# A change to a kernel

A Trainium2 kernel in raw Bass. Each change is traced through the code before it is run; then its result is given, and at the end why.

## The inputs

From the reference program:

~~~python
kernel_name = 'mk_sandwich_d1_jaxref_r8_a56e11'
_drawn_inputs = setup_inputs
def setup_inputs(seed: int=0):
    np.random.seed(seed)
    _w = jnp.asarray
    def _L0_attn_setup():
        import jax, jax.numpy as jnp
        import numpy as np
        DIM = 128
        BATCH = 4
        SEQ = 512
        key = jax.random.key(seed)
        ks = jax.random.split(key, 5)
        s = 1.0 / np.sqrt(DIM)
        x = jax.random.normal(ks[0], (BATCH, SEQ, DIM), dtype=jnp.float32)
        W_in = jax.random.uniform(ks[1], (DIM, DIM), jnp.float32, -s, s)
        b_in = jax.random.uniform(ks[2], (DIM,), jnp.float32, -s, s)
        W_out = jax.random.uniform(ks[3], (DIM, DIM), jnp.float32, -s, s)
        b_out = jax.random.uniform(ks[4], (DIM,), jnp.float32, -s, s)
        decay = jnp.float32(0.25)
        mix = jnp.float32(0.5)
        return {'x': x, 'W_in': W_in, 'b_in': b_in, 'W_out': W_out, 'b_out': b_out, 'decay': decay, 'mix': mix}
    _L0_attn_in = _L0_attn_setup()
    def _L0_ffn_setup():
        import jax, jax.numpy as jnp
        import numpy as np
        E = 8
        TOPK = 2
        D = 128
        F = 512
        B, S = (2, 64)
        def _gmm(x, W, expert_onehot):
            return jnp.einsum('te,td,edf->tf', expert_onehot, x, W)
        key = jax.random.key(seed)
        k1, k2, k3, k4, k5 = jax.random.split(key, 5)
        scale_d = 1.0 / np.sqrt(D)
        scale_f = 1.0 / np.sqrt(F)
        return {'inputs': jax.random.normal(k1, (B, S, D), jnp.float32), 'gate_kernel': jax.random.normal(k2, (D, E), jnp.float32) * scale_d, 'w0': jax.random.normal(k3, (E, D, F), jnp.float32) * scale_d, 'w1': jax.random.normal(k4, (E, D, F), jnp.float32) * scale_d, 'wo': jax.random.normal(k5, (E, F, D), jnp.float32) * scale_f}
    _L0_ffn_in = _L0_ffn_setup()
    _d = {'L0_attn_x': _L0_attn_in['x'], 'L0_attn_W_in': _L0_attn_in['W_in'], 'L0_attn_b_in': _L0_attn_in['b_in'], 'L0_attn_W_out': _L0_attn_in['W_out'], 'L0_attn_b_out': _L0_attn_in['b_out'], 'L0_attn_decay': _L0_attn_in['decay'], 'L0_attn_mix': _L0_attn_in['mix'], 'L0_ffn_gate_kernel': _L0_ffn_in['gate_kernel'], 'L0_ffn_w0': _L0_ffn_in['w0'], 'L0_ffn_w1': _L0_ffn_in['w1'], 'L0_ffn_wo': _L0_ffn_in['wo']}
    _x0 = _d['L0_attn_x']
    _d['L0_attn_x'] = jax.random.normal(jax.random.fold_in(jax.random.key(seed), 1), (8, 512, 128), dtype=_x0.dtype)
    del _x0
    return _d
def setup_inputs(seed=0):
    import zlib
    import numpy as np
    out = dict(_drawn_inputs(seed))
    spreads = {}
    factors = {}
    for name, (base, spread) in spreads.items():
        noise = np.random.default_rng([zlib.crc32(name.encode()), seed]).standard_normal(out[name].shape)
        drawn = base * np.exp(spread * noise) if base else spread * noise
        out[name] = jnp.asarray(drawn.astype(out[name].dtype))
    for name, factor in factors.items():
        out[name] = (out[name] * factor).astype(out[name].dtype)
    return out
~~~

## The kernel

This version passes the check below. Parts that the changes do not touch are left out, as marked.

~~~python
from contextlib import ExitStack
import concourse.bass as bass
from concourse import mybir
F32 = mybir.dt.float32
BF16 = mybir.dt.bfloat16
I32 = mybir.dt.int32
U32 = mybir.dt.uint32
ALU = mybir.AluOpType
ACT = mybir.ActivationFunctionType
AX = mybir.AxisListType
P = 128
B, S, D = 8, 512, 128
E, F, K = 8, 512, 2
T = B * S
G = S // P
FC = F // P
EPS = 1e-5
REGION = T + P
ROW = D + 3
TILES = T * K // P + E - 1
SPARE = TILES - T * K // P
# ... lines 22 to 34 left out
RING = 16
Y_SLOTS = 4
ROWS = 3
REST = 6
X_LOADS = 5
PAIRS = 4
ROOT2, ROOT3 = 3, 3
FIRST_IN_SLOTS = 3
WIDE = D + E
RANK_AT, TOTAL_AT, EARLY_AT = G * E, 2 * G * E, 2 * G * E + E
GROUPS = ((0, 2), (2, 4), (4, 6), (6, 7), (7, 8))
SD_GROUPS = ((0, 2), (2, 4), (4, 6), (6, 7), (7, 8))
def sandwich_kernel(nc, x_in, w_in_in, b_in_in, w_out_in, b_out_in, decay_in, mix_in,
                    gate_in, w0_in, w1_in, wo_in, out):
    ctx = ExitStack()
    with ctx:
        def sb(name, shape, dt=F32):
            return ctx.enter_context(nc.sbuf_tensor("sb_" + name, shape, dt))
        def sem(name):
            return ctx.enter_context(nc.semaphore(name))
        def pair(name, shape, dt=F32):
# ... lines 56 to 62 stand in the diff
        w_out_wide = sb("w_out_wide", [P, WIDE])
        gate = sb("gate", [P, E])
# ... lines 65 to 74 left out
        mix = sb("mix", [P, 1])
# ... lines 76 to 92 left out
        stats1, mv1 = ([sb(f"{name}_{n}", [P, G, w]) for n in range(REST)] for name, w in (
            ("stats1", 6), ("mv1", 2)))
        sd1, rs1, nm1 = ([sb(f"{name}_{n}", [P, G]) for n in range(REST)] for name in (
            "sd1", "rs1", "nm1"))
        stats2, stats3 = (pair(f"stats{n}_", [P, G, 6]) for n in (2, 3))
        mv2, mv3 = (pair(f"mv{n}_", [P, G, 2]) for n in (2, 3))
        sd2, sd3 = (pair(f"sd{n}_", [P, G]) for n in (2, 3))
        rs2, rs3 = (pair(f"rs{n}_", [P, G]) for n in (2, 3))
        rest_stats, rest_mv = (sb(n, [P, (B - REST) * G, w]) for n, w in (
            ("rest_stats", 6), ("rest_mv", 2)))
        rest_sd, rest_rs, rest_nm, rest_root = (sb(n, [P, (B - REST) * G]) for n in (
            "rest_sd", "rest_rs", "rest_nm", "rest_root"))
        nm3 = pair("nm3_", [P, G])
        nm2 = sb("nm2", [P, B * G])
        early = sb("early", [P, 12 * S])
# ... lines 108 to 115 stand in the diff
        choice8 = pair("choice8_", [P, G, 8], U32)
        choice_f = pair("choice_f", [P, K, G])
        onehot = pair("onehot", [P, K, G, E], BF16)
        taken = pair("taken", [P, G + 1, E], BF16)
# ... lines 120 to 146 left out
        tile_expert = sb("tile_expert", [P, TILES])
        tile_chunk_i = sb("tile_chunk_i", [P, TILES], I32)
        tile_row_i = sb("tile_row_i", [P, TILES], I32)
# ... lines 150 to 154 left out
        y_weight = pair("y_weight", [P, PAIRS])
        y_pair = pair("y_pair", [P, PAIRS], I32)
        xeT = pair("xeT", [P, P])
# ... lines 158 to 172 left out
        bank = [ctx.enter_context(nc.psum_tensor(f"bank{n}", [P, 512], F32)) for n in range(8)]
        p_l1, p_l2 = bank[1:3]
        p_xeT = bank[0][:, 0:P]
# ... lines 176 to 190 stand in the diff
            at = EARLY_AT + E if b == FIRST_IN_SLOTS else 0
            return p_choice(b)[:, at:at + G * E]
# ... lines 193 to 204 left out
            "gate_sum", "gate_c", "fold_ps", "fold", "bias_split"))
# ... lines 206 to 212 stand in the diff
        rest = {n: sem("rest_" + n) for n in "stats mv sd rs nm root".split()}
# ... lines 214 to 219 left out
        s_rows_in = [sem(f"tile_in{n}") for n in range(RING)]
# ... lines 221 to 226 left out
        def wait(eng, s, value):
            if value > 0:
                eng.wait_ge(s, value)
        def wait_apart(eng, s, value):
            eng.wait_ge(s, value).then_inc(s_apart, 1)
# ... lines 232 to 234 left out
        def first_tile(p):
            return (0, EARLY_TILES)[p] if p < 2 else STEP * (p - 1)
# ... lines 237 to 242 stand in the diff
        def slots():
            for t in range(TILES + 5):
                yield t // STEP, t % STEP, t
        def is_tile(t):
            return 0 <= t < TILES
        def is_batch(b):
            return 0 <= b < B
        def batch_at(t, ahead):
            b, odd = divmod(t + ahead, STEP)
            return b + 1 if odd == 0 and FIRST_IN_SLOTS <= b + 1 < B else None
        block = ctx.enter_context(nc.Block())
        @block.sync
# ... lines 255 to 261 stand in the diff
                    "p (e f) -> p e f", e=E), w.rearrange("e d f -> d e f")
                             ).then_inc(s_w_in[n], 16)
            load_x(0, 0, 1)
            sp.dma_start(gate[:], gate_in).then_inc(s_small, 16)
            load_x(1, 1, 2)
            sp.dma_start(b_rows[:, 0:D], b_out_in.rearrange("(o n) -> o n", o=1).broadcast_to(
                [BIAS_ROWS, D])).then_inc(s_bias_in, 16)
            load_x(2, 2, 3)
            sp.wait_ge(s_small, 16 * 7)
            load_x(3, 3, 4)
            load_x(4, 4, B)
            load_w(0, w0_in)
# ... lines 274 to 282 stand in the diff
                if p == PHASES:
                    sp.wait_ge(a["count"], B)
                    for e in range(E):
                        first = sp.value_load(pad_start_i[0:1, e:e + 1], min_val=e * REGION,
                                              max_val=e * REGION + T)
# ... lines 288 to 293 stand in the diff
                    sp.wait_ge(s_sent[b % ROWS], sent_by(b))
                if p == PHASES:
# ... lines 296 to 303 stand in the diff
            pairs = pair_rows[:].rearrange("(b p n) d -> p b (n d)", b=B, p=P)
            results = out.rearrange("b (j p) d -> p b j d", p=P)
            def load_pairs(g):
                first, end = GROUPS[g]
                sp.dma_start(pairs_of(first, end).rearrange("p (b n) -> p b n", b=end - first),
                             pairs[:, first:end]).then_inc(s_pairs_in[g], 16)
            def load_half(n):
                cols = pair_cols // 2
                first = pairs_in[B - 1][:, n * cols:(n + 1) * cols]
                sp.dma_start(first, pairs[:, B - 1, n * cols:(n + 1) * cols]
                             ).then_inc(s_half_in[n], 16)
# ... lines 315 to 325 stand in the diff
                load_pairs(g)
            wait_sent(OLD_TILES)
            load_pairs(3)
            sp.wait_ge(d["out"], 2)
            write_out(0)
            wait_sent(TILES)
            load_half(0)
            load_half(1)
            sp.wait_ge(s_half_in[1], 16)
            sp.wait_ge(d["out"], 5)
            write_out(3)
            sp.wait_ge(d["out"], 6)
            write_out(1)
            sp.wait_ge(d["out"], 7)
            write_out(2)
            sp.wait_ge(d["out_end"], 1)
            write_half(1)
            sp.wait_ge(d["out_end"], 2)
            write_half(0)
            sp.wait_ge(s_out, 16 * (len(GROUPS) + 1))
        @block.gpsimd
        def _(pool):
# ... lines 348 to 415 left out
            def send_y(t):
                if not is_tile(t):
                    return
                slot, group = t % Y_SLOTS, t // PAIRS
                if t % PAIRS == 0:
                    wait_apart(pool, c["y_pair"], group + 1)
# ... lines 422 to 437 left out
            def one_over_sd(g, first, end):
                pool.wait_ge(d["mv"], end)
                pool.tensor_tensor(
                    sd4[:, first * G:end * G], mv4[:, first * G:end * G, 1],
                    eps[:].broadcast_to([P, (end - first) * G]), ALU.add).then_inc(d["sd"], 1)
# ... lines 443 to 464 left out
        def _(act):
# ... lines 466 to 474 left out
            def root(k, b, mv, sd):
                n = b % len(mv)
                act.wait_ge(a[f"mv{k}"], b + 1)
                act.activation(sd[n][:], mv[n][:, :, 1], ACT.Sqrt,
                               bias=eps[:]).then_inc(a[f"sd{k}"], 1)
            def normalise1(b, first, end):
                if b < REST:
                    rs, nm, at = rs1[b], nm1[b], 0
                else:
                    rs, nm, at = rest_rs, rest_nm, (b - REST) * G
                if first == 0 and b < REST:
                    act.wait_ge(a["nm1"], b + 1)
                elif first == 0:
                    act.wait_ge(rest["nm"], 1)
                for j in range(first, end):
                    last = act.activation(xn1[b % 2][:, j, :], x_tile(b, j), ACT.Identity,
                                          scale=rs[:, at + j:at + j + 1],
                                          bias=nm[:, at + j:at + j + 1])
                if end == G:
                    last.then_inc(a["xn1"], 1)
# ... lines 495 to 505 stand in the diff
                if first == 0:
# ... lines 507 to 512 left out
                for j in range(first, end):
                    last = act.activation(to[:, j, 0:D], x_tile(b, j), ACT.Identity,
                                          scale=rs3[n][:, j:j + 1], bias=nm3[n][:, j:j + 1])
                if end == G:
# ... lines 517 to 522 stand in the diff
                to_norm1, to_shift, to_relu = (
                    [batch_at(t, n) for n in ahead] for ahead in ((22, 21, 20), (18,), (16,)))
                norm3_now, norm3_next = batch_at(t, 10), batch_at(t, 9)
                if part == 0:
# ... lines 527 to 549 left out
            def first_part(t):
                if is_tile(t):
                    act.wait_ge(c["xeT_ps"], t + 1)
                    act.activation(xeT[t % 2][:], p_xeT, ACT.Copy).then_inc(c["xeT"], 1)
# ... lines 554 to 558 left out
            def chunk_of(t):
# ... lines 560 to 566 left out
                chunks[t] = act.value_load(tile_chunk_i[0:1, t:t + 1], min_val=0,
                                           max_val=(E - 1) * FC)
# ... lines 569 to 574 left out
            def take_y(t):
                if is_tile(t):
                    act.wait_ge(c["y_ps"], t + 1)
                    wait(act, s_y_sent[t % Y_SLOTS], 16 * (t // Y_SLOTS))
                    group = t // PAIRS
                    if t % PAIRS == 0:
                        wait_apart(act, c["y_weight"], group + 1)
                    act.activation(y_rows[t % Y_SLOTS][:], p_y[t % 2][:, 0:D], ACT.Copy,
# ... lines 583 to 592 stand in the diff
                if first == 0:
                    act.wait_ge(d["nm"], g + 1)
                for n in range(b * G + first, b * G + end):
# ... lines 596 to 604 left out
            def normalise_last():
# ... lines 606 to 608 left out
                                          scale=rs4[:, n:n + 1], bias=nm4[:, n:n + 1])
# ... lines 610 to 646 stand in the diff
                    normalise3(2, 0, G)
# ... lines 648 to 670 left out
        def _(dve):
# ... lines 672 to 680 left out
            dve.memset(taken[0][:, G, :], 0.0).then_inc(s_const, 1)
            def constants():
                dve.wait_ge(s_pool_const, 1)
                dve.tensor_copy(expert_f[:], expert_i[:])
# ... lines 685 to 690 stand in the diff
                dve.tensor_scalar(decay_row[:].rearrange("p (j n) -> p j n", j=G),
                                  ones_f[:, None, :].broadcast_to([P, G, P]), decay[:], None,
                                  ALU.mult)
                dve.wait_ge(s_wT_ps, 1)
                dve.tensor_copy(w_inT[:], p_wT[:, 0:D])
                dve.tensor_copy(w_out_wide[:, 0:D], p_wT[:, D:2 * D]).then_inc(s_wT, 1)
                dve.tensor_scalar(b_cols[:], ones_f[:, 0:BIAS_ROWS], b_col[:], None, ALU.mult)
                dve.wait_ge(s_gate_sum, 1)
                dve.scalar_tensor_tensor(out=gate_c[:], in0=p_fold[:, 0:E], scalar=-1.0 / D,
                                         in1=gate[:], op0=ALU.mult,
                                         op1=ALU.add).then_inc(s_gate_c, 1)
# ... lines 702 to 706 left out
            def mean_var(k, b, mv, of):
                wait_apart(dve, a[f"stats{k}"], b + 1)
                n = b % len(mv)
                for j in range(G):
                    last = dve.bn_aggr(mv[n][:, j, :], of[n][:, j, :])
                last.then_inc(a[f"mv{k}"], 1)
# ... lines 713 to 724 left out
            def sums1(b):
                dve.wait_ge(s_x[min(b, X_LOADS - 1)], 16)
                for j in range(G):
                    last = dve.bn_stats(stats1[b][:, j, :], x_tile(b, j))
                last.then_inc(a["stats1"], 1)
            def offset1(b):
                inverse(1, b, REST, sd1, rs1)
                minus_mean_over_sd(nm1[b][:], b, mv1, rs1).then_inc(a["nm1"], 1)
            def rest_sums(first, end):
# ... lines 734 to 740 stand in the diff
                dve.wait_ge(rest["stats"], 1)
                for n in range((B - REST) * G):
                    last = dve.bn_aggr(rest_mv[:, n, :], rest_stats[:, n, :])
                last.then_inc(rest["mv"], 1)
            def rest_offset():
                dve.wait_ge(rest["rs"], 1)
                dve.scalar_tensor_tensor(out=rest_nm[:], in0=rest_mv[:, :, 0], scalar=-1.0,
                                         in1=rest_rs[:], op0=ALU.mult,
                                         op1=ALU.mult).then_inc(rest["nm"], 1)
# ... lines 750 to 758 stand in the diff
                dve.wait_ge(a["hidden"], b + 1)
                dve.tensor_tensor_scan(states[b % 2], decay_row[:], hidden[b % 2], 0.0, ALU.mult,
                                       ALU.add).then_inc(a["states"], 1)
            def sums2(b):
                wait_apart(dve, a["attn_ps"], b + 1)
                for j in range(G):
                    last = dve.bn_stats(stats2[b % 2][:, j, :], p_attn(b, j)[:, 0:D])
# ... lines 766 to 782 stand in the diff
                wait_apart(dve, a["x1"], b + 1)
                for j in range(G):
                    last = dve.bn_stats(stats3[b % 2][:, j, :], x_tile(b, j))
                last.then_inc(a["stats3"], 1)
            def offset3(b):
# ... lines 788 to 822 stand in the diff
            def choose(b):
                n = b % 2
                dve.wait_ge(a["choice"], b + 1)
                dve.tensor_copy(choice_f[n][:], choice8[n][:, :, 0:K].rearrange(
                    "p j k -> p k j")).then_inc(a["choice_f"], 1)
                dve.wait_ge(a["choice_f"], b + 1)
                dve.tensor_tensor(
                    onehot[n][:].rearrange("p k j e -> p (k j) e"),
                    expert_f[:, None, :].broadcast_to([P, K * G, E]),
                    choice_f[n][:].rearrange("p k j -> p (k j)")[:, :, None].broadcast_to(
                        [P, K * G, E]), ALU.is_equal).then_inc(a["onehot"], 1)
                dve.wait_ge(a["onehot"], b + 1)
                dve.tensor_tensor(taken[n][:, 0:G, :], onehot[n][:, 0], onehot[n][:, 1],
                                  ALU.add).then_inc(a["taken"], 1)
                dve.wait_ge(a["taken"], b + 1)
                with nc.allow_low_precision("whole numbers up to 32"):
                    dve.tensor_reduce(taken[1 - n][:, G, :],
                                      taken[n][:].rearrange("p j e -> p e j"), axis=AX.X,
                                      op=ALU.add).then_inc(a["total"], 1)
            def tags(b):
                n, to = b % 2, row[b % ROWS]
                if b >= ROWS:
                    dve.wait_ge(s_sent[b % ROWS], sent_by(b - ROWS))
                if b == ROWS + 1:
                    dve.wait_ge(s_early_sent, EARLY_SENDS)
                dve.wait_ge(a["choice_f"], b + 1)
                dve.tensor_copy(to[:, :, D + 1], choice_f[n][:, 0, :])
                dve.wait_ge(a["gap"], b + 1)
                dve.tensor_tensor(to[:, :, D + 2], gap[n][:], rs3[n][:], ALU.mult)
            def put(b):
# ... lines 853 to 959 left out
                done["last"] = signal(dve.tensor_copy(first_c[:, 0:E], used[:, 0:E]))
# ... lines 961 to 1047 left out
                done["last"] = signal(dve.tensor_scalar(last_c[:, 2 * E:], tiles_i[:], float(P),
                                                        None, ALU.mult))
            def table_slot(p, s, part):
# ... lines 1051 to 1079 left out
                elif p >= 3:
                    if s == 0 and part == 0:
                        full_tiles(p)
                    elif s == 1 and part == 0:
# ... lines 1084 to 1121 stand in the diff
                    dve.wait_ge(c["l2_ps"], t + 1)
                    dve.tensor_tensor(gated[t % 2][:], p_l2[:], silu[t % 2][:],
                                      ALU.mult).then_inc(c["gated"], 1)
            chunks = {}
            def chunk_of(t):
# ... lines 1127 to 1133 left out
                chunks[t] = dve.value_load(tile_chunk_i[0:1, t:t + 1], min_val=0,
                                           max_val=(E - 1) * FC)
            def fetch_w1(t):
                if not is_tile(t):
                    return
# ... lines 1139 to 1152 stand in the diff
                                  taken_rows[:, ring:ring + n, D],
                                  ALU.add).then_inc(c["y_pair"], 1)
                dve.wait_ge(c["tanh"], group + 1)
                dve.scalar_tensor_tensor(
                    out=signed[:, 0:n], in0=not_first[:, 0:n], scalar=-0.5,
                    in1=tanh_gap[group % 2][:, 0:n], op0=ALU.add,
                    op1=ALU.mult).then_inc(c["signed"], 1)
                dve.wait_ge(c["signed"], group + 1)
                dve.tensor_scalar(y_weight[group % 2][:, 0:n], signed[:, 0:n], 0.5, None,
                                  ALU.add).then_inc(c["y_weight"], 1)
# ... lines 1163 to 1186 left out
            def offset(g):
                first, end = SD_GROUPS[g]
                dve.wait_ge(d["rs"], g + 1)
                dve.scalar_tensor_tensor(out=nm4[:, first * G:end * G],
                                         in0=mv4[:, first * G:end * G, 0], scalar=-1.0,
                                         in1=rs4[:, first * G:end * G], op0=ALU.mult,
                                         op1=ALU.mult).then_inc(d["nm"], 1)
            def normalise4(g, b, first, end):
                dve.wait_ge(d["nm"], g + 1)
                for n in range(b * G + first, b * G + end):
                    last = dve.tensor_scalar(sums(n), sums(n), rs4[:, n:n + 1], nm4[:, n:n + 1],
                                             ALU.mult, ALU.add)
                last.then_inc(d["normed_here"], 1)
            def one_over_last():
                last = slice((B - 1) * G, B * G)
# ... lines 1202 to 1208 stand in the diff
                add(b)
            def add_here(b):
                dve.wait_ge(d["normed_here"], b - 4)
# ... lines 1212 to 1219 stand in the diff
                expert_ends(p)
# ... lines 1221 to 1225 left out
            def start1(b):
                sums1(b)
                mean_var(1, b, mv1, stats1)
            def start2(b):
                sums2(b)
                mean_var(2, b, mv2, stats2)
            def start3(b):
# ... lines 1233 to 1297 stand in the diff
                    table_start(2)
# ... lines 1299 to 1380 left out
        def _(pe):
            pe.wait_ge(s_pool_const, 1)
            def turn_w():
                pe.wait_ge(s_small, 16 * 7)
                pe.transpose(p_wT[:, 0:D], w_in[:], ident[:])
                pe.transpose(p_wT[:, D:2 * D], w_out[:], ident[:]).then_inc(s_wT_ps, 1)
# ... lines 1387 to 1393 left out
            def turn1(b):
# ... lines 1395 to 1401 stand in the diff
                last.then_inc(a["xn1T_ps"], 1)
            def times_w_in(b):
# ... lines 1404 to 1410 stand in the diff
                    pe.wait_ge(s_fold, 1)
# ... lines 1412 to 1418 stand in the diff
                              b_parts[:, None, :].broadcast_to([BIAS_ROWS, G // 2, WIDE]),
# ... lines 1420 to 1425 left out
            def times_gate(b):
                pe.wait_ge(a["xn1T"], b + 1)
                if b > 3:
                    pe.wait_ge(a["xg"], b)
                    pe.wait_ge(a["count"], b - 1)
                for j in range(G):
                    last = pe.matmul(p_xg(b)[:, j * E:(j + 1) * E],
                                     xn1T[b % 2][:, j * P:(j + 1) * P], gate[:], start=True, stop=True)
                last.then_inc(a["xg_ps"], 1)
            def ranks(b):
                n = b % 2
                pe.wait_ge(a["total"], b + 1)
                if b > 2:
                    pe.wait_ge(a["count"], b)
                pe.matmul(p_total(b), ones_b[:], taken[1 - n][:, G, :], start=True, stop=True)
                if b == 1:
                    for j in (0, 1, G):
                        pe.matmul(p_early(b), ones_b[:], taken[n][:, j, :], start=(j == 0),
                                  stop=(j == G))
                pe.matmul(p_rank(b), before_b[:],
                          taken[n][:, 0:G, :].rearrange("p j e -> p (j e)"), start=True,
                          stop=False)
                for j in range(G - 1):
                    pe.matmul(p_rank(b)[:, (j + 1) * E:G * E], ones_b[:],
                              taken[n][:, j:j + 1, :].broadcast_to([P, G - 1 - j, E]),
                              start=False, stop=False)
                pe.matmul(p_rank(b), ones_b[:],
                          taken[n][:, G:G + 1, :].broadcast_to([P, G, E]), start=False,
                          stop=True).then_inc(a["rank_ps"], 1)
# ... lines 1455 to 1469 left out
            def turn_tile(t):
                if is_tile(t):
                    pe.wait_ge(s_rows_in[t % RING], 16 * (t // RING + 1))
# ... lines 1473 to 1480 left out
            def chunk_of(t):
                if is_tile(t):
# ... lines 1483 to 1485 left out
                    chunks[t] = pe.value_load(tile_chunk_i[0:1, t:t + 1], min_val=0,
                                              max_val=(E - 1) * FC)
            def two_layers(t):
# ... lines 1489 to 1492 left out
                wait(pe, c["silu"], t)
                layer(p_l1, xeT[n][:], w0_now[n]).then_inc(c["l1_ps"], 1)
                pe.wait_ge(c["w1_now"], t + 1)
                wait(pe, c["gated"], t)
                layer(p_l2, xeT[n][:], w1_now[n]).then_inc(c["l2_ps"], 1)
            def last_layer(t):
                if not is_tile(t):
                    return
# ... lines 1501 to 1507 stand in the diff
                    wo = w_raw_chunks[:, bass.ds(chunks[t] + (2 * W_CHUNKS + n), 1), :]
                    last = pe.matmul(p_y[t % 2][:, 0:D], gated[t % 2][:, n * P:(n + 1) * P],
# ... lines 1510 to 1512 left out
            def fill(bank, n):
                for _ in range(n):
                    pe.matmul(bank[:], ones_b[:], ones_b[:, None, :].broadcast_to([P, FC, P]),
                              start=True, stop=True)
            turn_w()
            turn1(0)
# ... lines 1519 to 1527 stand in the diff
            times_w_out(1)
# ... lines 1529 to 1539 stand in the diff
                turn_tile(t)
                if t == 0:
# ... lines 1542 to 1547 stand in the diff
                a_slot(t, 1)
# ... lines 1549 to 1567 left out
~~~

## The check

Each version is built for the chip and then run in the instruction-level simulator with its race detector on. The run must end, and the outputs must be finite and agree with the reference within bounds. A version can fail by a data race, a semaphore race, a deadlock, NaN or inf, wrong values, a read of memory that it has not written, or a refusal by the build. The simulator fills memory that was never written with NaN and refuses most reads of bytes that still belong to an earlier tile.

## Change 1, to the kernel above

~~~diff
--- before.py
+++ after.py
@@ -56,7 +56,7 @@
             return [sb(f"{name}{n}", shape, dt) for n in range(2)]
         expert_rows = nc.dram_tensor("expert_rows", [E * REGION + SPARE * P, ROW], F32)
         pair_rows = nc.dram_tensor("pair_rows", [T * K, D], F32)
-        x = sb("x", [P, B * G, D])
+        x = sb("x", [P, B * G, WIDE])
         w_raw = sb("w_raw", [P, 3 * WCOLS])
         w_raw_chunks = w_raw[:].rearrange("p (c d) -> p c d", d=D)
         w_inT = sb("w_inT", [P, D])
@@ -108,8 +108,6 @@
         mixed, hidden, xn1_flat, shifted, states, xn1T = (
             [early[:, n * S:(n + 1) * S] for n in (k, k + 1)] for k in range(0, 12, 2))
         xn1 = [flat.rearrange("p (j d) -> p j d", j=G) for flat in xn1_flat]
-        scaled_x, scaled_a, logits = (pair(n, [P, G, E]) for n in (
-            "scaled_x", "scaled_a", "logits"))
         gap = pair("gap", [P, G])
         row = [sb(f"row{n}", [P, G, ROW]) for n in range(ROWS)]
         top8 = pair("top8_", [P, G, 8])
@@ -176,15 +174,14 @@
         p_y = bank[4:6]
         p_wT, p_fold = bank[5][:, 0:2 * D], bank[2][:, 0:3 * E]
         def p_turned(b):
+            return {0: bank[3], 1: bank[4], 2: bank[0]}.get(b, bank[6])
+        def p_hidden(b):
             return {1: bank[4], 2: bank[0]}.get(b, bank[6])
         def p_halves(b):
             return (bank[4], bank[5]) if b in (1, 2) else (bank[6], bank[7])
         def p_attn(b, j):
             half = p_halves(b)[j // (G // 2)]
             return half[:, j % (G // 2) * WIDE:(j % (G // 2) + 1) * WIDE]
-        def p_gate_part(b, h):
-            return p_halves(b)[h][:, 0:2 * WIDE].rearrange(
-                "p (j c) -> p j c", c=WIDE)[:, :, D:WIDE]
         def p_choice(b):
             return {0: bank[1], 1: bank[2]}.get(b, bank[3])
         def p_xg(b):
@@ -206,7 +203,7 @@
         s_apart = sem("waited_apart")
         names_a = ("stats1 mv1 sd1 rs1 xn1 xn1T_ps shifted mixed hidden_ps hidden states attn_ps "
                    "nm1 nm3 stats2 mv2 sd2 rs2 x1 nm2 stats3 mv3 sd3 rs3 xn2 "
-                   "xn1T xg_ps xg ag logits top8 gap choice choice_f onehot taken total "
+                   "xn1T xg_ps xg top8 gap choice choice_f onehot taken total "
                    "rank_ps rank place4 place count late2 late3 late_rs2 late_rs3")
         a = {n: sem("a_" + n) for n in names_a.split()}
         s_sent = [sem(f"rows_sent{n}") for n in range(ROWS)]
@@ -237,6 +234,8 @@
         def tiles_of_phase(p):
             return range(first_tile(p), first_tile(p + 1) if p < PHASES else TILES)
         def x_tile(b, j):
+            return x[:, b * G + j, 0:D]
+        def x_wide(b, j):
             return x[:, b * G + j, :]
         def sums(n):
             return half_of_pairs(n // G, 0)[:, n % G, :]
@@ -255,7 +254,7 @@
         def _(sp):
             tokens = x_in.rearrange("b (j p) d -> p (b j) d", p=P)
             def load_x(n, first, end):
-                sp.dma_start(x[:, first * G:end * G],
+                sp.dma_start(x[:, first * G:end * G, 0:D],
                              tokens[:, first * G:end * G]).then_inc(s_x[n], 16)
             def load_w(n, w):
                 sp.dma_start(w_raw[:, n * WCOLS:(n + 1) * WCOLS].rearrange(
@@ -274,9 +273,10 @@
             load_w(1, w1_in)
             sp.dma_start(w_raw[:, 2 * WCOLS:].rearrange("p (e c n) -> p e c n", e=E, c=FC),
                          wo_in.rearrange("e (c p) n -> p e c n", p=P)).then_inc(s_w_in[2], 16)
-            def load_tile(t):
-                first = sp.value_load(tile_row_i[0:1, t:t + 1], min_val=0,
-                                      max_val=E * REGION + (SPARE - 1) * P)
+            def first_row(t):
+                return sp.value_load(tile_row_i[0:1, t:t + 1], min_val=0,
+                                     max_val=E * REGION + (SPARE - 1) * P)
+            def load_tile(t, first):
                 sp.dma_start(taken_rows[:, t % RING, :],
                              expert_rows[bass.ds(first, P), :]).then_inc(s_rows_in[t % RING], 16)
             for p in range(PHASES + 1):
@@ -288,6 +288,7 @@
                         sp.dma_start(expert_rows[bass.ds(first, P), :],
                                      pad_row[:]).then_inc(s_pads, 16)
                 sp.wait_ge(s_table, p + 1)
+                row_of_first = first_row(first_tile(p))
                 if p == 0:
                     sp.wait_ge(s_early_sent, EARLY_SENDS)
                 for b in range(max(0, p - ROWS + 1), p + 1):
@@ -296,8 +297,9 @@
                     sp.wait_ge(s_pads, 16 * E)
                     sp.wait_ge(s_spare, 16 * SPARE)
                 for t in tiles_of_phase(p):
-                    wait(sp, c["y_pair"], (t - RING) // PAIRS + 1)
-                    load_tile(t)
+                    wait(sp, c["y_weight"], (t - RING) // PAIRS + 1)
+                    wait(sp, c["xeT"], t - RING + 1)
+                    load_tile(t, row_of_first if t == first_tile(p) else first_row(t))
             def wait_sent(tiles):
                 for n in range(Y_SLOTS):
                     sp.wait_ge(s_y_sent[n], 16 * len(range(n, tiles, Y_SLOTS)))
@@ -315,11 +317,11 @@
             def write_out(g):
                 first, end = GROUPS[g]
                 sp.dma_start(results[:, first:end],
-                             x[:, first * G:end * G].rearrange("p (b j) d -> p b j d", j=G)
+                             x[:, first * G:end * G, 0:D].rearrange("p (b j) d -> p b j d", j=G)
                              ).then_inc(s_out, 16)
             def write_half(n):
                 sp.dma_start(results[:, B - 1, 2 * n:2 * n + 2],
-                             x[:, (B - 1) * G + 2 * n:(B - 1) * G + 2 * n + 2]
+                             x[:, (B - 1) * G + 2 * n:(B - 1) * G + 2 * n + 2, 0:D]
                              ).then_inc(s_out, 16)
             wait_sent(FIRST_OLD_TILES)
             for g in range(3):
@@ -495,11 +497,12 @@
             def shift(b):
                 if b == 0:
                     act.wait_ge(s_const, 2)
+                act.wait_ge(a["xn1T_ps"], b + 1)
                 act.activation(shifted[b % 2][:, 1:S], p_turned(b)[:, 0:S - 1], ACT.Copy,
                                scale=one_minus_mix[:]).then_inc(a["shifted"], 1)
             def relu(b):
                 act.wait_ge(a["hidden_ps"], b + 1)
-                act.activation(hidden[b % 2], p_turned(b)[:], ACT.Relu,
+                act.activation(hidden[b % 2], p_hidden(b)[:], ACT.Relu,
                                bias=b_in[:]).then_inc(a["hidden"], 1)
             def normalise3(b, first, end):
                 n, to = b % 2, row[b % ROWS]
@@ -517,6 +520,8 @@
                     last.then_inc(a["xn2"], 1)
             def keep_turned(b):
                 act.wait_ge(a["xn1T_ps"], b + 1)
+                if b == 0:
+                    act.wait_ge(a["mixed"], 1)
                 wait(act, a["xg_ps"], b - 1)
                 act.activation(xn1T[b % 2], p_turned(b)[:], ACT.Copy).then_inc(a["xn1T"], 1)
             def a_slot(t, part):
@@ -583,10 +588,12 @@
                                    scale=y_weight[group % 2][:, t % PAIRS:t % PAIRS + 1]
                                    ).then_inc(c["y"], 1)
             def tanh_of_gaps(t):
-                if not is_tile(t) or (t % PAIRS != PAIRS - 1 and t != TILES - 1):
+                last = t + 1
+                if not is_tile(last) or (last % PAIRS != PAIRS - 1 and last != TILES - 1):
                     return
-                first, group = t - t % PAIRS, t // PAIRS
-                n, ring = t + 1 - first, first % RING
+                first, group = last - last % PAIRS, last // PAIRS
+                n, ring = last + 1 - first, first % RING
+                act.wait_ge(s_rows_in[last % RING], 16 * (last // RING + 1))
                 act.activation(tanh_gap[group % 2][:, 0:n], taken_rows[:, ring:ring + n, D + 2],
                                ACT.Tanh, scale=0.5).then_inc(c["tanh"], 1)
             def normalise4(g, b, first, end):
@@ -610,37 +617,37 @@
                 last.then_inc(d["normed_end"], 1)
             root(1, 0, mv1, sd1)
             normalise1(0, 0, G)
-            keep_turned(0)
             shift(0)
             root(1, 1, mv1, sd1)
+            keep_turned(0)
             normalise1(1, 0, G)
             relu(0)
-            root(1, 2, mv1, sd1)
             keep_turned(1)
             shift(1)
+            root(1, 2, mv1, sd1)
             normalise1(2, 0, G)
             root(1, 3, mv1, sd1)
+            root(1, 4, mv1, sd1)
             root(2, 0, mv2, sd2)
             relu(1)
             keep_turned(2)
             shift(2)
             root(3, 0, mv3, sd3)
+            normalise1(3, 0, G)
             normalise3(0, 0, G)
-            normalise1(3, 0, G)
+            root(1, 5, mv1, sd1)
+            root(2, 1, mv2, sd2)
             relu(2)
-            root(2, 1, mv2, sd2)
             keep_turned(3)
             shift(3)
             root(3, 1, mv3, sd3)
-            root(1, 4, mv1, sd1)
             normalise3(1, 0, G)
-            relu(3)
-            root(1, 5, mv1, sd1)
             root(2, 2, mv2, sd2)
             chunk_of(0)
             fetch_w0(0)
             root(3, 2, mv3, sd3)
             act.activation(unused[:], eps[:], ACT.Silu)
+            relu(3)
             for k, s, t in slots():
                 first_part(t)
                 if t == 0:
@@ -685,6 +692,7 @@
                 dve.tensor_scalar(region_f[:], expert_i[:], float(REGION), None, ALU.mult)
                 dve.tensor_copy(token2_f[:], token2_i[:])
                 dve.tensor_copy(tile_f[:], tile_i[:])
+            def weights():
                 dve.wait_ge(s_small, 16 * 7)
                 dve.tensor_scalar(one_minus_mix[:], mix[:], -1.0, 1.0, ALU.mult,
                                   ALU.add).then_inc(s_const, 1)
@@ -734,7 +742,7 @@
                 if first == 0:
                     dve.wait_ge(s_x[X_LOADS - 1], 16)
                 for n in range(first, end):
-                    last = dve.bn_stats(rest_stats[:, n, :], x[:, REST * G + n, :])
+                    last = dve.bn_stats(rest_stats[:, n, :], x[:, REST * G + n, 0:D])
                 if end == (B - REST) * G:
                     last.then_inc(rest["stats"], 1)
             def rest_mean_var():
@@ -750,9 +758,11 @@
                 dve.tensor_tensor(rest_root[:], rest_sd[:], rest_rs[:],
                                   ALU.mult).then_inc(rest["root"], 1)
             def mix_rows(b):
-                dve.wait_ge(a["xn1T"], b + 1)
+                if b > 0:
+                    dve.wait_ge(a["xn1T"], b + 1)
                 dve.wait_ge(a["shifted"], b + 1)
-                dve.scalar_tensor_tensor(out=mixed[b % 2], in0=xn1T[b % 2], scalar=mix[:],
+                rows = xn1T[b % 2] if b > 0 else p_turned(0)[:]
+                dve.scalar_tensor_tensor(out=mixed[b % 2], in0=rows, scalar=mix[:],
                                          in1=shifted[b % 2], op0=ALU.mult,
                                          op1=ALU.add).then_inc(a["mixed"], 1)
             def scan(b):
@@ -766,17 +776,17 @@
                 last.then_inc(a["stats2"], 1)
             def residual(b):
                 inverse(2, b, ROOT2, sd2, rs2)
+                dve.wait_ge(a["xg"], b + 1)
                 for j in range(G):
                     last = dve.scalar_tensor_tensor(
-                        out=x_tile(b, j), in0=p_attn(b, j)[:, 0:D],
-                        scalar=rs2[b % 2][:, j:j + 1], in1=x_tile(b, j), op0=ALU.mult,
-                        op1=ALU.add)
+                        out=x_wide(b, j), in0=p_attn(b, j), scalar=rs2[b % 2][:, j:j + 1],
+                        in1=x_wide(b, j), op0=ALU.mult, op1=ALU.add)
                 last.then_inc(a["x1"], 1)
                 minus_mean_over_sd(nm2[:, b * G:(b + 1) * G], b, mv2, rs2).then_inc(a["nm2"], 1)
             def add_nm2(b):
                 dve.wait_ge(a["nm2"], b + 1)
                 dve.wait_ge(a["xn2"], b + 1)
-                dve.tensor_tensor(x[:, b * G:(b + 1) * G], x[:, b * G:(b + 1) * G],
+                dve.tensor_tensor(x[:, b * G:(b + 1) * G, 0:D], x[:, b * G:(b + 1) * G, 0:D],
                                   nm2[:, b * G:(b + 1) * G, None].broadcast_to([P, G, D]),
                                   ALU.add).then_inc(d["x1"], 1)
             def sums3(b):
@@ -788,35 +798,28 @@
                 inverse(3, b, ROOT3, sd3, rs3)
                 wait(dve, a["xn2"], b - 1)
                 minus_mean_over_sd(nm3[b % 2][:], b, mv3, rs3).then_inc(a["nm3"], 1)
-            def gate_logits(b):
-                n, roots = b % 2, sd1[b][:] if b < REST else rest_root[
+            def gate_of_x(b):
+                roots = sd1[b][:] if b < REST else rest_root[
                     :, (b - REST) * G:(b - REST + 1) * G]
                 dve.wait_ge(a["xg_ps"], 4 if b == 2 else b + 1)
                 if b == REST:
                     dve.wait_ge(rest["root"], 1)
-                dve.tensor_tensor(scaled_x[n][:], p_xg(b).rearrange("p (j e) -> p j e", j=G),
+                dve.tensor_tensor(x[:, b * G:(b + 1) * G, D:WIDE],
+                                  p_xg(b).rearrange("p (j e) -> p j e", j=G),
                                   roots[:, :, None].broadcast_to([P, G, E]),
                                   ALU.mult).then_inc(a["xg"], 1)
-                for h in range(2):
-                    first, end = h * G // 2, (h + 1) * G // 2
-                    last = dve.tensor_tensor(
-                        scaled_a[n][:, first:end, :], p_gate_part(b, h),
-                        rs2[n][:, first:end, None].broadcast_to([P, G // 2, E]), ALU.mult)
-                last.then_inc(a["ag"], 1)
-                dve.wait_ge(a["xg"], b + 1)
-                dve.wait_ge(a["ag"], b + 1)
-                dve.tensor_tensor(logits[n][:], scaled_x[n][:], scaled_a[n][:],
-                                  ALU.add).then_inc(a["logits"], 1)
             def top(b):
                 n = b % 2
-                wait_apart(dve, a["logits"], b + 1)
+                wait_apart(dve, a["x1"], b + 1)
                 for j in range(G):
-                    last = dve.max(top8[n][:, j, :], logits[n][:, j, :])
+                    last = dve.max(top8[n][:, j, :], x_wide(b, j)[:, D:WIDE])
                 last.then_inc(a["top8"], 1)
+            def choice(b):
+                n = b % 2
                 wait_apart(dve, a["top8"], b + 1)
                 for j in range(G):
                     last = dve.max_index(choice8[n][:, j, :], top8[n][:, j, :],
-                                         logits[n][:, j, :])
+                                         x_wide(b, j)[:, D:WIDE])
                 last.then_inc(a["choice"], 1)
                 dve.tensor_tensor(gap[n][:], top8[n][:, :, 1], top8[n][:, :, 0],
                                   ALU.subtract).then_inc(a["gap"], 1)
@@ -1084,38 +1087,40 @@
                         expert_ends(p)
                     elif s == 1:
                         experts_past(p)
-                    elif s == 3 and part == 0:
                         experts_of_tiles(p)
-                    elif s == 3:
+                    elif s == 2 and part == 1:
                         rows_skipped(p)
-                    elif s == 5 and part == 0:
                         rows_of_tiles(p)
+                    elif s == 7 and part == 1:
                         use_tiles(p)
             def a_slot(t, part):
                 to_mix, to_scan, to_sums2, to_residual, to_top, to_choose, to_put = (
-                    batch_at(t, ahead) for ahead in (18, 16, 14, 12, 11, 10, 9))
+                    batch_at(t, ahead) for ahead in (17, 16, 14, 12, 11, 10, 9))
                 if part == 0:
                     if to_sums2 is not None:
                         start2(to_sums2)
                     if to_residual is not None:
                         residual(to_residual)
-                    if to_choose is not None:
-                        choose(to_choose)
-                    if to_put is not None:
-                        put(to_put)
-                else:
-                    if to_mix is not None:
-                        mix_rows(to_mix)
-                    if to_scan is not None:
-                        scan(to_scan)
-                    if to_residual is not None:
-                        gate_logits(to_residual)
-                        start3(to_residual)
                     if to_top is not None:
                         top(to_top)
                     if to_choose is not None:
                         offset3(to_choose)
-                        tags(to_choose)
+                        choose(to_choose)
+                    if to_mix is not None:
+                        mix_rows(to_mix)
+                    if to_put is not None:
+                        put(to_put)
+                    if to_mix is not None:
+                        gate_of_x(to_mix)
+                else:
+                    if to_scan is not None:
+                        scan(to_scan)
+                    if to_residual is not None:
+                        start3(to_residual)
+                    if to_top is not None:
+                        choice(to_top)
+                    if to_put is not None:
+                        tags(to_put)
             def times_gate_curve(t):
                 if is_tile(t):
                     dve.wait_ge(c["silu"], t + 1)
@@ -1139,14 +1144,16 @@
                 dve.tensor_copy(w1_now[t % 2][:].rearrange("p (c f) -> p c f", f=D),
                                 w_raw_chunks[:, bass.ds(chunks[t] + W_CHUNKS, FC), :]).then_inc(c["w1_now"], 1)
             def pairs_of_tiles(t):
-                if not is_tile(t) or (t % PAIRS != PAIRS - 1 and t != TILES - 1):
+                last = t + 1
+                if not is_tile(last) or (last % PAIRS != PAIRS - 1 and last != TILES - 1):
                     return
-                first, group = t - t % PAIRS, t // PAIRS
-                n, ring = t + 1 - first, first % RING
+                first, group = last - last % PAIRS, last // PAIRS
+                n, ring = last + 1 - first, first % RING
+                dve.wait_ge(s_rows_in[last % RING], 16 * (last // RING + 1))
                 for old in range(first - 2 * PAIRS, first - PAIRS):
                     wait(dve, s_y_sent[old % Y_SLOTS], 16 * (old // Y_SLOTS + 1))
                 dve.tensor_tensor(not_first[:, 0:n], taken_rows[:, ring:ring + n, D + 1],
-                                  tile_expert[:, first:t + 1],
+                                  tile_expert[:, first:last + 1],
                                   ALU.not_equal).then_inc(c["not_first"], 1)
                 dve.wait_ge(c["not_first"], group + 1)
                 dve.tensor_tensor(y_pair[group % 2][:, 0:n], not_first[:, 0:n],
@@ -1202,7 +1209,7 @@
                 dve.wait_ge(d["sd"], len(SD_GROUPS))
                 dve.reciprocal(rs4[:, last], sd4[:, last]).then_inc(d["rs"], 1)
             def add(b):
-                dve.tensor_tensor(x[:, b * G:(b + 1) * G], x[:, b * G:(b + 1) * G],
+                dve.tensor_tensor(x[:, b * G:(b + 1) * G, 0:D], x[:, b * G:(b + 1) * G, 0:D],
                                   half_of_pairs(b, 0), ALU.add).then_inc(d["out"], 1)
             def add_normed(b):
                 dve.wait_ge(d["normed"], b + 1)
@@ -1212,8 +1219,8 @@
                 add(b)
             def add_last(j):
                 return dve.tensor_tensor(
-                    x[:, (B - 1) * G + j:(B - 1) * G + j + 2],
-                    x[:, (B - 1) * G + j:(B - 1) * G + j + 2],
+                    x[:, (B - 1) * G + j:(B - 1) * G + j + 2, 0:D],
+                    x[:, (B - 1) * G + j:(B - 1) * G + j + 2, 0:D],
                     half_of_pairs(B - 1, 0)[:, j:j + 2], ALU.add)
             def table_start(p):
                 full_tiles(p)
@@ -1233,65 +1240,67 @@
                 sums3(b)
                 mean_var(3, b, mv3, stats3)
             start1(0)
+            constants()
             offset1(0)
-            constants()
             start1(1)
+            weights()
+            offset1(1)
             fold_gate()
             mix_rows(0)
-            offset1(1)
             start1(2)
-            sums1(3)
+            start1(3)
+            offset1(2)
             scan(0)
-            offset1(2)
             mix_rows(1)
-            mean_var(1, 3, mv1, stats1)
+            offset1(3)
+            start1(4)
+            gate_of_x(0)
             start2(0)
             residual(0)
             start3(0)
-            gate_logits(0)
+            top(0)
             offset3(0)
-            offset1(3)
-            top(0)
+            choice(0)
             choose(0)
             tags(0)
+            put(0)
             scan(1)
-            put(0)
             mix_rows(2)
-            sums1(4)
+            start1(5)
+            gate_of_x(1)
             start2(1)
-            mean_var(1, 4, mv1, stats1)
+            offset1(4)
             residual(1)
+            offset1(5)
             start3(1)
-            gate_logits(1)
+            top(1)
             offset3(1)
-            top(1)
+            choice(1)
             choose(1)
             tags(1)
             put(1)
             scan(2)
             table_start(0)
-            mix_rows(3)
             table_end(0)
             use_tiles(0)
-            sums1(5)
+            gate_of_x(2)
             start2(2)
-            mean_var(1, 5, mv1, stats1)
             residual(2)
+            mix_rows(3)
             start3(2)
             chunk_of(0)
             fetch_w1(0)
-            gate_logits(2)
+            top(2)
             offset3(2)
-            top(2)
+            choice(2)
             choose(2)
             tags(2)
-            offset1(4)
-            put(2)
-            offset1(5)
             for k, s, t in slots():
                 if t == 0:
                     table_start(1)
                 elif t == 1:
+                    put(FIRST_IN_SLOTS - 1)
+                    gate_of_x(FIRST_IN_SLOTS)
                     table_end(1)
                 elif t == 2:
                     use_tiles(1)
@@ -1395,7 +1404,6 @@
                 pe.wait_ge(a["xn1"], b + 1)
                 if b >= 3:
                     pe.wait_ge(a["x1"], b if b > 3 else 1)
-                    pe.wait_ge(a["ag"], b if b > 3 else 1)
                 for j in range(G):
                     last = pe.transpose(p_turned(b)[:, j * P:(j + 1) * P], xn1[b % 2][:, j, :],
                                         ident[:])
@@ -1404,7 +1412,7 @@
                 if b == 0:
                     pe.wait_ge(s_wT, 1)
                 pe.wait_ge(a["mixed"], b + 1)
-                pe.matmul(p_turned(b)[:], w_inT[:], mixed[b % 2], start=True,
+                pe.matmul(p_hidden(b)[:], w_inT[:], mixed[b % 2], start=True,
                           stop=True).then_inc(a["hidden_ps"], 1)
             def times_w_out(b):
                 if b == 0:
@@ -1412,7 +1420,6 @@
                     pe.wait_ge(s_split, 6)
                 if b == 2:
                     pe.wait_ge(a["x1"], b)
-                    pe.wait_ge(a["ag"], b)
                 pe.wait_ge(a["hidden"], b + 1)
                 for half in p_halves(b):
                     pe.matmul(half[:, 0:2 * WIDE], ones_b[0:BIAS_ROWS, :],
@@ -1501,7 +1508,6 @@
                 if t == 0:
                     pe.wait_ge(s_w_in[2], 16)
                     pe.wait_ge(a["x1"], 3)
-                    pe.wait_ge(a["ag"], 3)
                 pe.wait_ge(c["gated"], t + 1)
                 wait(pe, c["y"], t - 1)
                 for n in range(FC):
@@ -1519,9 +1525,9 @@
             fold_gate()
             times_w_in(0)
             turn1(1)
+            times_gate(0)
             times_w_out(0)
             times_w_in(1)
-            times_gate(0)
             turn1(2)
             times_gate(1)
             ranks(0)
@@ -1529,11 +1535,10 @@
             times_w_in(2)
             turn1(3)
             times_gate(2)
+            times_gate(3)
             ranks(1)
             times_w_out(2)
-            times_gate(3)
             times_w_in(3)
-            ranks(2)
             for k, s, t in slots():
                 if is_tile(t - 1):
                     pe.wait_ge(c["xeT"], t)
@@ -1542,6 +1547,8 @@
                     pe.wait_ge(a["count"], 2)
                     fill(p_l1, 2)
                 two_layers(t - 1)
+                if t == 1:
+                    ranks(FIRST_IN_SLOTS - 1)
                 a_slot(t, 0)
                 chunk_of(t)
                 last_layer(t - 2)
~~~

### Trace

1. Hunks in order.
- `x` grows from D to WIDE = 136 columns. `scaled_x`, `scaled_a` and `logits` go.
- `p_turned(0)` moves to bank 3, new `p_hidden` keeps 6/4/0, and `p_gate_part` goes. Semaphores `ag` and `logits` go. `x_wide` is new, and loads and stores of `x` are sliced 0:D.
- SP: the first row is read before other waits, and ring reuse waits on `y_weight` and `xeT`.
- ACT: `shift` waits on `xn1T_ps`, `relu` reads `p_hidden`, `keep_turned(0)` waits on `mixed`, `tanh_of_gaps` runs a tile early, and the prologue is reordered.
- DVE: `constants` is split, `mix_rows(0)` reads PSUM, `residual` covers 136 columns, and `gate_of_x`, `top` and `choice` replace `gate_logits` and `top`.
- DVE also has new table slots, a new `a_slot`, an earlier `pairs_of_tiles` and a reordered prologue.
- PE: waits on `ag` go, and `times_gate` and `ranks(2)` move.

2. Space. `x` adds 32*8*4 = 1024 bytes per partition. The removed pairs free 3*2*4*8*4 = 768. Net growth is 256 bytes, small, so no sum is needed.

3. Does bank 3 serve turned(0) safely? PE `turn1(0)` writes it. ACT `shift(0)` waits `xn1T_ps` 1 and reads it. DVE `mix_rows(0)` waits `shifted` 1 and reads it as its only PSUM tensor input, with `shifted` in SBUF. ACT `keep_turned(0)` waits `mixed` 1. `times_gate(2)` is the next writer of bank 3 and waits `xn1T` 3, which ACT posts after `keep_turned(0)`. The three readers are serialised.

4. Banks 6, 4 and 0. `times_w_in(1)` overwrites bank 4 after `mixed` 2, and `mix_rows(1)` waits both `xn1T` 2 and `shifted` 2, so both ACT reads ended. `times_w_out(b)` waits `hidden` b+1, so relu has read the bank. Reuse of an attention bank waits `x1`. Does `x1` now cover the gate columns, with `ag` gone? `residual` reads `p_attn(b, j)` whole, and the last of these reads posts `x1`, so the removed wait is covered.

5. Who writes `x[..., D:WIDE]` before `residual` reads it? `gate_of_x(b)` writes xg times roots and posts `xg`; `residual` has `dve.wait_ge(a["xg"], b + 1)`. In the loop `gate_of_x` runs at ahead 17 and `residual` at 12. For b=3 it runs at t==1. Then `top` waits `x1` b+1 and `choice` waits `top8`. Logits equal x part plus attention part times rs2, as before. The values stand.

6. Prologue deadlock? DVE `offset1(2)` precedes `scan(0)` and needs `root(1,2)`. ACT reaches that after relu(0), keep_turned(1) and shift(1). relu(0) needs `times_w_in(0)`, thus `mixed` 1, already issued on DVE. shift(1) needs `turn1(1)`, thus `nm1` 2, also issued. No cycle there. `gate_of_x(2)` waits `xg_ps` 4, so `times_gate(3)` needs `xn1T` 4. ACT has root(1,5) and root(2,1) before keep_turned(3), fed by start1(5) and start2(1), both before `gate_of_x(2)`. `turn1(3)` needs `x1` 1 and `nm1` 4, both earlier. `times_w_out(2)` needs `x1` 2, from `residual(1)`, also earlier. It closes.

7. `times_w_in(3)` needs `mixed` 4; `mix_rows(3)` follows `residual(2)`, which needs `times_w_out(2)`, earlier on PE. relu(3) now sits after root(3,2), whose `start3(2)` comes after `mix_rows(3)`. No cycle.

8. Ring. SP reloading tile t waits `y_weight` for t-RING's group and `xeT` t-15. `y_weight` waits `signed`, which waits `tanh`, and that chain follows `y_pair`; so every reader of the slot's columns is done. The early tanh and pairs calls gain `s_rows_in[last % RING]` waits. For last=3 at t=2 the threshold is 16. Tile 19 uses slot 3 with threshold 32. Tiles first..last-1 were already turned by PE or share earlier waits only in part; do they cover tile 2 when the group is 0..3? `first_part(t)` on ACT runs `xeT_ps` t+1 = 3, implying rows 0 to 2 arrived, and the DVE gate work of preceding tiles depends on those as well. Nothing unordered is evident for them, though call positions are partly left out.

9. DVE `a_slot`. Take b=4 and the slot t where `batch_at(t, 9)` is 4. Part 0 calls `put(to_put)`. Part 1, later in the same slot, calls `tags(to_put)`. Before the change `tags(to_choose)` ran at ahead 10 in part 1 and `put` one slot later at ahead 9, so tags came first. The prologue still has tags(0), put(0); tags(1), put(1); tags(2), then put(2) at t==1.

10. Does anything signal the writes of `tags`? It writes `to[:, :, D + 1]` with `tensor_copy` and `to[:, :, D + 2]` with `tensor_tensor`, and neither has `then_inc`. Only a later signalled DVE instruction can show that they finished. The row sends to `expert_rows` need the places from ranks. The body of `put` and the Pool sends are left out, but the `rank`, `place` and `count` semaphores belong to that step, and the pool code is not in the diff.

11. Could an unchanged Pool wait still cover them? Formerly a place or count increment of `put(b)` followed tags(b) in DVE order, and so it covered the tag columns. Now `put(b)` increments before tags(b) is issued. ACT's `xn2` does not cover columns D+1 and D+2. The `choice_f` and `gap` semaphores precede tags too. tags itself waits for `s_sent` of b-3, not b. So a send of `row[b % ROWS]` for b = 3..7 can read columns D+1 and D+2 while DVE writes them.

12. Consequence on values: a late tag leaves the columns of batch b-3 in the sent row, giving a wrong expert tag and gap. The detector, however, meets the unordered SBUF read and write first. No NaN arises, since the slot was written by b-3.

13. Weighing: banks, logits columns, ring and prologue waits close. The uncovered tag writes after `put` are present for every looped batch, independent of timing. The hidden send waits are the only doubt. Forecast: a data race between the DVE tag writes into `row` and the outgoing row DMA.

Verdict before the run: it fails with a data race (chance of passing: 13 in 100).

### Result

The version failed with a data race.

~~~text
RaceCondition: Single-core race (core 0)
WRITE(sb_row0) without proper synchronization with prior op READ(sb_row0) that updates rows_sent0 to 144, but this WRITE only waited on rows_sent0 >= 128. The prior op is SDMA packets on SWDGE queue 0 (qPoolDynamic) engines 0,1,2,3,4,5,6,7,8,9,10,11,12,13,14,15 (#35 on engine 0).
Prior Instruction I-1491 :  PL DMACopy out=[dt.float32@expert_rows_set:[[131, 34688], [1, 131]]] in=[dt.float32@sb_row0_set:[[524, 128], [1, 131]], dt.int32@sb_place0_set:[[8, 128], [1, 1]], R[Pool_last_index_1489]] queue=qPoolDynamic mode=Copy oob_is_err=True cce_op=AluOpType.bypass single_packet=False ant_dge_precooked=False  update:S[rows_sent0]+=16
Current Instruction I-4540 : DVE TensorCopy wait:S[a_choice_f]>=4 out=[dt.float32@sb_row0_set+129:[[524, 128], [131, 4]]] in=[dt.float32@sb_choice_f1_set:[[8, 128], [1, 4]]] 
~~~

## Trying a fix

Steps 9 to 11 found it: in `a_slot`, `tags(to_put)` follows `put(to_put)`. The DVE TensorCopy, on `sb_row0` with a_choice_f>=4, is `tags(3)`; it waited for rows_sent0>=128, while the qPoolDynamic read raises it to 144. `tags` must again precede `put`, at `to_choose`.

~~~diff
--- before.py
+++ after.py
@@ -1120,6 +1120,6 @@
                     if to_top is not None:
                         choice(to_top)
-                    if to_put is not None:
-                        tags(to_put)
+                    if to_choose is not None:
+                        tags(to_choose)
             def times_gate_curve(t):
                 if is_tile(t):
~~~

With `tags` at ahead 10 and `put` at ahead 9, the signalled instructions of `put(b)` again follow both tag writes, as in the prologue. `choose`, `offset3` and `choice` of that batch come earlier on DVE, so the waits on `choice_f` and `gap` close, and the wait on older sends stands where it passed before. No count or space changes. What remains is a later fault in the left-out slot code, such as `gate_of_x` at ahead 17 against `times_gate`; that is the smaller likelihood. Chance of passing: 87 in 100.

The patched version passed the check.

The run confirms that with `tags` ahead of `put` the check passes; the patched version was not run on a chip. The patch cures the fault. It restores the one old call, `tags(to_choose)`, and so gives up the move of the tags into the slot of `put`; calling `tags(to_put)` just before `put(to_put)` in part 0 would also keep the tag writes ahead of the signals of `put`. The forecast's "signalled instructions of `put(b)`" is a guess at left-out lines.

## Why change 1 failed

The rule, from the Trainium skill's overview, is that engines run in parallel and unsynchronised access to the same memory is a real hazard. Before the change the tag writes needed no signal of their own: `tags` ran one slot ahead of `put`, so the signals of `put`, likely the place values that the sends use, came after them on DVE. A chip would be harmed: the send can carry the tag and gap of batch b-3, giving wrong pair rows and weights.

The trace in hindsight. The trace's forecast was right. Steps 9 and 11 decided it, and both hold: step 9 saw the two calls change places, and step 11 saw that `tags` waits only for the sends of batch b-3.

Steps 10 and 11 rested on the left-out body of `put` and the left-out Pool sends. The result settles that doubt: no wait there covers the tag writes. The closings of steps 3 to 8 agree with the patched version passing the simulator, since it shares those lines. Step 12's stale values were not seen, because the detector stopped the run first.

To carry over. When a reschedule moves an unsignalled write, find the later signalled instruction on the same engine that stood for it, and check that the write still comes before it for every consumer, DMA sends included, or that the consumer waits on some other signal that follows the write. Compare the loop's order with the prologue's.
